# A change to a kernel

A Trainium2 kernel in raw Bass. Each change is traced through the code before it is run; then its result is given, and at the end why.

## The inputs

From the reference program:

~~~python
kernel_name = 'mk_vit_tower_d1_tok_img256_r4_82aa3e'
~~~

The reference program's inputs, by name, type and shape:

~~~text
x: float32 [2, 64, 64, 64]
L0_tok_conv1_w: float32 [16, 64]
L0_tok_conv1_b: float32 [16]
L0_tok_bn_gamma: float32 [16]
L0_tok_bn_beta: float32 [16]
L0_tok_bn_mean: float32 [16]
L0_tok_bn_var: float32 [16]
L0_tok_conv2_w: float32 [9, 16]
L0_tok_conv2_b: float32 [9]
L0_attn_edge_index: int32 [2, 16384]
L0_attn_Wq: float32 [64, 64]
L0_attn_bq: float32 [64]
L0_attn_Wk: float32 [64, 64]
L0_attn_bk: float32 [64]
L0_attn_Wv: float32 [64, 64]
L0_attn_bv: float32 [64]
L0_attn_Wo: float32 [64, 64]
L0_attn_bo: float32 [64]
L0_attn_gamma: float32 [64]
L0_attn_beta: float32 [64]
L0_ffn_Wr: float32 [64, 8]
L0_ffn_br: float32 [8]
L0_ffn_W1: float32 [8, 64, 128]
L0_ffn_b1: float32 [8, 128]
L0_ffn_W2: float32 [8, 128, 64]
L0_ffn_b2: float32 [8, 64]
L0_ffn_gamma: float32 [64]
L0_ffn_beta: float32 [64]
~~~

## The kernel

This version passes the check below. Parts that the changes do not touch are left out, as marked.

~~~python
from contextlib import ExitStack
import concourse.bass as bass
from concourse import mybir
ALU = mybir.AluOpType
ACT = mybir.ActivationFunctionType
AX = mybir.AxisListType.X
F32 = mybir.dt.float32
BF16 = mybir.dt.bfloat16
FP16 = mybir.dt.float16
I32 = mybir.dt.int32
U32 = mybir.dt.uint32
P = 128
# ... lines 13 to 18 left out
):
    B, C, IH, IW = x.shape
    CR = conv1_w.shape[0]
    KK = conv2_w.shape[0]
    D = IW
    N = C * IH
    EDGES = edge_index.shape[1]
    NODES = 512
    H = 8
    DH = D // H
    HEADS = B * H
    NE, _, HID = W1.shape
    TOPK = 2
    CAPACITY = float(-(-B * N * 5 // (4 * NE)))
    TILE = 512
    TILES = N // TILE
# ... lines 35 to 37 left out
    CHUNKS = EDGES // P
    GROUP = 16
# ... lines 40 to 42 left out
    Q_PART = [0, 0, 1, 1, 0, 2, 1, 2]
    K_PART = [0, 1, 0, 1, 2, 0, 2, 1]
    MAXROW = DH * len(Q_PART)
    KROWS = MAXROW + 3
    HPR = HEADS // 2
    MB = NODES // P
    with ExitStack() as ctx:
        def sb(name, shape, dt=F32):
            return ctx.enter_context(nc.sbuf_tensor(name, shape, dt))
        def sem(name):
            return ctx.enter_context(nc.semaphore(name))
# ... lines 54 to 57 left out
        q_stack = region_a[:, :].bitcast(BF16).rearrange("p (h n) -> p h n", h=HEADS)
        k_stack = region_b[:, :].bitcast(BF16).rearrange("p (h n) -> p h n", h=HEADS)
# ... lines 60 to 71 left out
        probs = region_c[:, 0:3 * 8 * TILE].rearrange("p (r g m n) -> p r g m n", r=3, g=4, m=2)
        pv_sb = region_c[:, QK0:QK0 + 2 * TILE].rearrange("p (q n) -> p q n", q=2)
# ... lines 74 to 94 left out
        mask_t = sb("mask_t", [P, MB, NODES], BF16)
        mask_n = sb("mask_n", [P, MB, NODES], BF16)
# ... lines 97 to 103 left out
        id_f = sb("id_f", [P, P])
        id_b = sb("id_b", [P, P], BF16)
# ... lines 106 to 108 left out
        sel_v = sb("sel_v", [P, D])
        sel_d = sb("sel_d", [P, D])
# ... lines 111 to 113 left out
        bn_col = sb("bn_col", [B * CR, 5])
        bn_tmp = sb("bn_tmp", [B * CR, 4])
# ... lines 116 to 127 left out
        ones_b = sb("ones_b", [HEADS * MB, 2, P], BF16)
        edge_ncol = sb("edge_ncol", [P, CHUNKS])
        edge_nval = sb("edge_nval", [P, CHUNKS])
        zb = sb("zb", [P, 4])
        sq = sb("sq", [P, 2, TILE])
# ... lines 133 to 141 stand in the diff
        rt = sb("rt", [B, 96])
        rt_idx = sb("rt_idx", [B, 8], U32)
        eye2 = sb("eye2", [B, B])
        ones2 = sb("ones2", [B, P])
# ... lines 146 to 149 left out
        w2_sel = sb("w2_sel", [P, B * TOPK, D])
        w2_mean = sb("w2_mean", [P, B * TOPK])
        w2_c = sb("w2_c", [P, B * TOPK, D])
        b1_sel = sb("b1_sel", [P, B * TOPK])
        b2_sel = sb("b2_sel", [P, TOPK])
        b2_mix = sb("b2_mix", [P, 1])
        c3b = sb("c3b", [P, 1])
# ... lines 157 to 211 stand in the diff
        def scalar_chunks(c):
            return sum(by_scalar(k) for k in range(c + 1))
        def head_of(u, hp, g):
            return 8 * u + 2 * g + hp
        BATCHES = [range(0, 4), range(4, TILES)]
# ... lines 217 to 225 left out
        def _(sp):
            sp.dma_start(edges[:, :, :], edge_index.rearrange("r (p c) -> p r c", p=P)).then_inc(S["edges_in"], 16)
            sp.wait_ge(S["zeroed"], 1)
            for b in range(B):
                sp.dma_start(w1_bd[C * b:C * b + C, CR * b:CR * b + CR],
# ... lines 231 to 238 stand in the diff
                             x[b].rearrange("c h w -> (c h) w").rearrange("(t p) w -> p t w", p=P))\
                    .then_inc(S["xtok_in"], 16)
            for n, w in enumerate((Wq, Wk, Wv, Wo)):
                for b in range(B):
                    sp.dma_start(qkvo[D * b:D * b + D, n, D * b:D * b + D], w).then_inc(S["weights_in"], 16)
            for n, v in enumerate((bq, bk, bv, bo, attn_gamma, attn_beta, ffn_gamma, ffn_beta)):
                sp.dma_start(cols[:, n:n + 1], cols_of(v, [[0, B], [1, D], [1, 1]])).then_inc(S["weights_in"], 16)
            sp.dma_start(bv_bc[:, :], cols_of(bv, [[0, P], [0, B], [1, D]])).then_inc(S["weights_in"], 16)
            sp.dma_start(wr_st[:, :], cols_of(Wr, [[0, B], [NE, D], [1, NE]])).then_inc(S["weights_in"], 16)
            sp.dma_start(br_bc[:, :], cols_of(br, [[0, B], [1, NE]])).then_inc(S["weights_in"], 16)
            sp.wait_ge(S["late_consts"], 1)
            sp.wait_ge(S["conv1_done"], TILES)
            for n in range(MAXROW, KROWS):
                sp.dma_start(q_stack[n:n + 1, :, :], ones_b[:, 0, :]).then_inc(S["stacks_in"], 16)
            sp.wait_ge(S["turned"], TILES)
            for n in range(MAXROW, KROWS):
                sp.dma_start(k_stack[n:n + 1, :, :], ones_b[:, 1, :]).then_inc(S["stacks_in"], 16)
            sp.wait_ge(S["qk_split"], 1)
            for n in range(3):
                sp.dma_start(part_dram[n].rearrange("q p n -> p q n"), qk_part[:, n, :, :]).then_inc(S["parts_out"], 16)
            sp.wait_ge(S["parts_out"], 48)
            for u in range(len(Q_PART)):
# ... lines 261 to 269 stand in the diff
                e = expert_of(sp, n)
                sp.dma_start(w1_sel[o, n, :], W1[bass.ds(e, 1), :, :].rearrange("e d f -> (e d) f"))\
                    .then_inc(w1_in[n], 16)
            for t in range(TILES):
                if t in BATCHES[-1]:
                    sp.wait_ge(S["o_copied_late"], t - BATCHES[-1][0] + 1)
                else:
                    sp.wait_ge(S["o_copied"], t + 1)
                for b in range(B):
                    sp.dma_start(out[b].rearrange("(t p) d -> p t d", p=P)[:, 4 * t:4 * t + 4, :],
                                 o_tok[:, 4 * t:4 * t + 4, D * b:D * b + D]).then_inc(S["stored"], 16)
            sp.wait_ge(S["stored"], 16 * B * TILES)
        @block.gpsimd
        def _(pool):
            steps = [0]
            def then(ins):
                steps[0] += 1
                ins.then_inc(S["chain_g"], 1)
                pool.wait_ge(S["chain_g"], steps[0])
            def diagonal(view, base, pattern):
                then(pool.affine_select(out=view, in_=view, compare_op=ALU.not_equal, fill=1.0, base=base,
                                        pattern=pattern, channel_multiplier=1))
# ... lines 292 to 310 left out
            pool.tensor_tensor(cent_m[:, :], id_f[:, :], mean_m[:, :], ALU.subtract).then_inc(S["consts_ready"], 1)
            then(pool.memset(ones_b[:, 0, :], 0.0))
            pool.memset(ones_b[:, 1, :], 1.0).then_inc(S["late_consts"], 1)
            vp = v_pad[:, :, :].rearrange("p m (g h o d) -> p m g h o d", h=2, o=4, d=DH)
            then(pool.memset(v_pad[:, :, :], 0.0))
            for m in range(MB):
                then(pool.memset(vp[:, m, :, 0, 1, :], 1.0))
                then(pool.memset(vp[:, m, :, 1, 3, :], 1.0))
            for m in (sel_v, sel_d, id_b, eye2, selb):
                then(pool.memset(m[:], 0.0))
            then(pool.memset(ones2[:, :], 1.0))
            diagonal(id_b[:, :], 0, [[-1, P]])
            diagonal(eye2[:, :], 0, [[-1, B]])
            for b in range(B):
                diagonal(selb[:, D * b:D * b + D], -b, [[0, D]])
            for m, off in ((sel_v, 0), (sel_d, DH)):
                diagonal(m[:, :].rearrange("p (g d) -> p g d", d=DH), -off, [[-2 * DH, D // DH], [-1, DH]])
            then(pool.memset(w1_sel[:, :, :], 0.0))
            pool.memset(msum[:, :], 0.0).then_inc(S["late_consts"], 1)
            for n in range(3 * TILES):
                pool.wait_ge(S["products"], n + 1)
                pool.tensor_tensor(prod[:, n % 4, 0, :], prod[:, n % 4, 0, :], prod[:, n % 4, 1, :], ALU.add)\
                    .then_inc(S["prod_half"], 1)
# ... lines 334 to 348 stand in the diff
                    .then_inc(S["b2_in"], 16)
            for t in range(TILES):
                pool.wait_ge(S["z3_ready"], t + 1)
                if t >= 4:
                    pool.wait_ge(S["var3_done"], t - 3)
                pool.tensor_tensor(sq3[:, t % 4, :], z3[:, tile_of(t)], z3[:, tile_of(t)], ALU.mult)\
                    .then_inc(S["sq3_ready"], 1)
        @block.vector
        def _(dve):
            steps = [0]
            def link(ins):
                steps[0] += 1
                ins.then_inc(S["chain_v"], 1)
                dve.wait_ge(S["chain_v"], steps[0])
# ... lines 363 to 365 left out
            for m in (id_f, mean_m, shift_m):
# ... lines 367 to 370 left out
            dve.wait_ge(S["edges_in"], 16)
# ... lines 372 to 374 left out
            nc.vector.tensor_scalar(edge_val[:, :], edge_hi[:, :], float(FIELD - 1), 1.0, ALU.mult, ALU.add)
            link(nc.vector.scalar_tensor_tensor(edge_col[:, :], edge_hi[:, :], -float(NODES // 2), edge_col[:, :],
                                                ALU.mult, ALU.add))
            nc.vector.tensor_scalar(edge_nval[:, :], edge_hi[:, :], -float(FIELD - 1), -1.0, ALU.mult, ALU.add)
            nc.vector.tensor_scalar(edge_ncol[:, :], edge_col[:, :], -1.0, None, ALU.mult).then_inc(S["edges_ready"], 1)
# ... lines 380 to 385 left out
            def onehots(chunks):
                for c in chunks:
                    k = c % GROUP
                    if c >= GROUP:
                        dve.wait_ge(S["chunk_counted"], c - GROUP + 1)
                    if not by_scalar(c):
                        nc.vector.tensor_scalar(col_hot[:, k, :], iota[:, 0:NODES // 2], edge_col[:, c:c + 1],
                                                edge_val[:, c:c + 1], ALU.is_equal, ALU.mult)
                    nc.vector.tensor_scalar(row_hot[:, k, :], iota[:, :], edge_row[:, c:c + 1], None, ALU.is_equal)\
# ... lines 395 to 408 stand in the diff
                nc.vector.tensor_tensor(
                    wd_t[:, w * n:w * n + w, :, :].rearrange("p t b k -> p t (b k)"),
                    ps[:, 4 + n, 0:w * B * KK].rearrange("p (t m) -> p t m", m=B * KK),
                    bass.AP(c2b_bc, 0, [[B * KK, P], [0, w], [1, B * KK]]), ALU.add).then_inc(S["wd_ready"], 1)
            dve.wait_ge(S["weights_in"], 16 * WEIGHT_DMAS)
            link(nc.vector.tensor_reduce(wo_mean[:, :], qkvo[:, 3, :], AX, ALU.add))
            nc.vector.tensor_copy(ccols[:, 0:1], cols[:, 3:4])
            nc.vector.tensor_copy(ccols[:, 2:3], cols[:, 7:8])
            link(nc.vector.tensor_scalar(wo_mean[:, :], wo_mean[:, :], 1.0 / D, None, ALU.mult))
            for b in range(B):
                o = slice(D * b, D * b + D)
                nc.vector.tensor_scalar(wo_c[o, o], qkvo[o, 3, o], wo_mean[o, 0:1], None, ALU.subtract)
            nc.vector.tensor_tensor(ccols[:, 1:2], cols[:, 5:6], cols[:, 7:8], ALU.add).then_inc(S["woc_ready"], 1)
            def weights(part):
# ... lines 423 to 432 left out
            def product(n):
# ... lines 434 to 436 left out
                nc.vector.tensor_tensor(
# ... lines 438 to 440 left out
                    ALU.mult).then_inc(S["products"], 1)
            def norm1(t):
                dve.wait_ge(S["rstd_ready"], t + 1)
                nc.vector.scalar_tensor_tensor(a1[:, tile_of(t)], ps[:, 2, :], zb[:, 2:3],
                                               rstd[:, t % 2, :], ALU.add, ALU.mult).then_inc(S["a1_ready"], 1)
            def split_qk(part):
# ... lines 447 to 458 left out
                elif part == 3:
# ... lines 460 to 464 left out
                    for hp in range(2):
                        nc.vector.tensor_tensor(vp[:, :, :, hp, 2 * hp, :], vs[:, :, :, hp, :],
                                                bass.AP(bv_bc, hp * DH, [[P, P], [0, MB], [2 * DH, HPR], [1, DH]]),
                                                ALU.add).then_inc(S["vpad_ready"], 1)
            def decode_mask():
                merge(GROUPS - 1)
                dve.wait_ge(S["counts_merged"], GROUPS)
                link(nc.vector.tensor_scalar(cnt, cnt_acc, FIELD - 1, None, ALU.bitwise_and))
                nc.vector.tensor_scalar(mask_t[:, 0:2, :], cnt.rearrange("p (a n) -> p a n", a=2),
                                        0.0, MASKED, ALU.is_equal, ALU.mult).then_inc(S["mask_ready"], 1)
                nc.vector.tensor_scalar(mask_t[:, 2:4, :], cnt_acc.rearrange("p (a n) -> p a n", a=2),
                                        float(FIELD), MASKED, ALU.is_lt, ALU.mult).then_inc(S["mask_ready"], 1)
            dve.wait_ge(S["wds_ready"], 6)
            dve.wait_ge(S["x_ready"], TILES)
            for s in range(TILES + 1):
                for j in range(3):
                    n = 3 * s + j
                    if s < TILES:
                        product(n)
                    if j == 0 and s >= 2:
                        norm1(s - 2)
                    if s < TILES:
                        onehots(beside_product(n))
# ... lines 488 to 494 stand in the diff
                dve.wait_ge(S["zr_ready"], k + 1)
                link(nc.vector.scalar_tensor_tensor(tnorm[:, 0, :], ps[:, norm_bank(k), :], zb[:, 1:2] if t == 0 else zb[:, 0:1],
                                                    rstd[:, 0, :], ALU.add, ALU.mult))
                nc.vector.scalar_tensor_tensor(h1[:, tile_of(t)], tnorm[:, 0, :], cols[:, 4:5], hb[:, tile_of(t)],
                                               ALU.mult, ALU.add).then_inc(S["h1_ready"], 1)
            def norm2(k):
                t = (k + 1) % TILES
                dve.wait_ge(S["r2_ready"], k + 1)
                link(nc.vector.scalar_tensor_tensor(a2[:, tile_of(t)], ps[:, norm_bank(k), :], zb[:, 3:4], rstd[:, 1, :],
                                                    ALU.add, ALU.mult))
                nc.vector.tensor_reduce(a2_sum[:, t:t + 1], a2[:, tile_of(t)], AX, ALU.add).then_inc(S["a2_ready"], 1)
            def norms(kind, k):
                if kind == "v":
# ... lines 508 to 529 stand in the diff
                link(nc.vector.reciprocal(att[o, :], ps[d, 6 + u, :]))
                nc.vector.tensor_tensor(att[o, :], ps[o, 6 + u, :], att[o, :], ALU.mult).then_inc(S["att_ready"], 1)
# ... lines 532 to 540 stand in the diff
                    attended(0)
            norm_z(LAST - 2)
            take_pv(1)
            attended(1)
            for kind, k in BEHIND:
                norms(kind, k)
            dve.wait_ge(S["a2_ready"], TILES)
            link(nc.vector.tensor_reduce(mcol[:, :], a2_sum[:, :], AX, ALU.add))
            nc.vector.tensor_copy(msum[0:D, 0:1], mcol[0:D, :])
            nc.vector.tensor_copy(msum[D:P, 1:2], mcol[D:P, :]).then_inc(S["ms_ready"], 1)
            lg, e1, rw, ld, v8 = (rt[:, 8 * k:8 * k + 8] for k in range(5))
            sc = [rt[:, 48 + k:49 + k] for k in range(8)]
            def softmax(src, tmp, dst, s_max, s_sum, turn):
                link(nc.vector.tensor_reduce(s_max, src, AX, ALU.max))
                nc.vector.tensor_scalar(s_max, s_max, -1.0, None, ALU.mult).then_inc(S["rt_step"], 1)
                dve.wait_ge(S["rt_exp"], turn)
                link(nc.vector.tensor_reduce(s_sum, tmp, AX, ALU.add))
                link(nc.vector.reciprocal(s_sum, s_sum))
                return nc.vector.tensor_scalar(dst, tmp, s_sum, None, ALU.mult)
# ... lines 560 to 571 left out
            nc.vector.tensor_scalar(sc[4], v8[:, 0:1], -1.0, None, ALU.mult).then_inc(S["rt_step"], 1)
# ... lines 573 to 582 left out
            dve.wait_ge(S["w2_in"], 16 * B * TOPK)
            link(nc.vector.tensor_reduce(w2_mean[:, :], w2_sel[:, :, :], AX, ALU.add))
            link(nc.vector.tensor_scalar(w2_mean[:, :], w2_mean[:, :], 1.0 / D, None, ALU.mult))
            for n in range(B * TOPK):
                last = nc.vector.tensor_scalar(w2_c[:, n, :], w2_sel[:, n, :], w2_mean[:, n:n + 1], wb4[:, n:n + 1],
                                               ALU.subtract, ALU.mult)
            last.then_inc(S["w2c_ready"], 1)
            dve.wait_ge(S["b2_in"], 16 * B * TOPK)
            link(nc.vector.tensor_tensor(b2_sel[:, :], b2_sel[:, :], wcol[:, :], ALU.mult))
            nc.vector.tensor_reduce(b2_mix[:, :], b2_sel[:, :], AX, ALU.add).then_inc(S["b2m_ready"], 1)
# ... lines 593 to 599 left out
            def finish(t):
                dve.wait_ge(S["r3_ready"], t + 1)
                link(nc.vector.tensor_tensor(tnorm[:, t % 2, :], z3[:, tile_of(t)], rstd3[:, t % 4, :], ALU.mult))
                nc.vector.scalar_tensor_tensor(h1[:, tile_of(t)], tnorm[:, t % 2, :], cols[:, 6:7], h1[:, tile_of(t)],
                                               ALU.mult, ALU.add).then_inc(S["o_ready"], 1)
# ... lines 605 to 613 left out
            for n, t in enumerate(late):
                mix(t)
                if n < len(early):
                    give(early[n])
            for t in late:
                finish(t)
# ... lines 620 to 625 stand in the diff
                ins.then_inc(S["chain_a"], 1)
                act.wait_ge(S["chain_a"], steps[0])
            def hot_columns(chunks):
                for c in chunks:
                    if by_scalar(c):
                        k, n = c % GROUP, scalar_chunks(c)
                        act.wait_ge(S["chunk_counted"], c - GROUP + 1)
                        if n > 2:
                            act.wait_ge(S["cols_hot"], n - 2)
                        nc.scalar.activation(hot_tmp[:, n % 2, :], iota[:, 0:NODES // 2], ACT.Square,
                                             bias=edge_ncol[:, c:c + 1]).then_inc(S["hot_squared"], 1)
                        act.wait_ge(S["hot_squared"], n)
# ... lines 638 to 644 stand in the diff
                act.wait_ge(S["chunk_counted"], GROUP * (g + 1))
                if g >= 1:
                    act.wait_ge(S["counts_merged"], g)
# ... lines 648 to 650 left out
            for t in range(TILES):
                act.wait_ge(S["conv1_done"], t + 1)
                nc.scalar.activation(y_relu[:, tile_of(t)], ps[0:B * CR, 4 + t % 2, :], ACT.Relu,
                                     bias=bn_tmp[:, 3:4], scale=bn_tmp[:, 2:3]).then_inc(S["relu_done"], 1)
            copy_counts(0)
            xp = x_pad.rearrange("p (c h) -> p c h", h=PAD)
            for t in range(TILES):
# ... lines 658 to 668 left out
            def rsqrt(src, ln, dst, var_sem, n, out_sem):
                act.wait_ge(S[var_sem], n)
                link(nc.scalar.activation(ln, src, ACT.Ln, bias=EPS))
                nc.scalar.activation(dst, ln, ACT.Exp, scale=-0.5).then_inc(S[out_sem], 1)
            act.wait_ge(S["woc_ready"], 1)
            act.wait_ge(S["edges_ready"], 1)
            act.wait_ge(S["iota_ready"], 1)
            hot_columns(beside_product(0))
            for s in range(TILES + 1):
                for j in range(3):
# ... lines 679 to 694 left out
                    if s >= 1 and j == 2:
                        t = s - 1
                        if t >= 2:
                            act.wait_ge(S["a1_ready"], t - 1)
# ... lines 699 to 704 left out
                if s == TILES:
                    for n in range(MB):
                        act.wait_ge(S["mask_turned"], n + 1)
                        nc.scalar.activation(mask_n[:, n, :], ps[:, 6 + n % 2, 0:256].bitcast(BF16), ACT.Copy)\
                            .then_inc(S["mask_n_ready"], 1)
            def z_square(k):
# ... lines 711 to 713 left out
                nc.scalar.activation(sq[:, 0, :], ps[:, norm_bank(k), :], ACT.Square, bias=zb[:, 1:2] if k == LAST else zb[:, 0:1])\
# ... lines 715 to 725 left out
            def c_rsqrt(k):
                if k >= 1:
                    act.wait_ge(S["a2_ready"], k)
                    act.wait_ge(S["r2_ready"], k)
# ... lines 730 to 750 stand in the diff
                act.wait_ge(S["rt_step"], turn + 1)
                nc.scalar.activation(rt[:, 8:16], rt[:, 0:8], ACT.Exp, bias=rt[:, 48 + 2 * turn:49 + 2 * turn])\
                    .then_inc(S["rt_exp"], 1)
            act.wait_ge(S["rt_step"], 3)
            nc.scalar.activation(rt[:, 56:58], rt[:, 32:34], ACT.Exp, bias=rt[:, 52:53]).then_inc(S["rt_exp"], 1)
# ... lines 756 to 763 stand in the diff
                for n in range(B * TOPK):
                    act.wait_ge(S["up_done"], B * TOPK * t + n + 1)
                    if t >= 2:
                        act.wait_ge(S["down_done"], t - 1)
                    nc.scalar.activation(hid[:, t % 2, n, :], ps[:, n, :], ACT.Gelu, bias=b1_sel[:, n:n + 1])\
# ... lines 769 to 785 left out
        def _(pe):
            def count(chunks):
                for c in chunks:
                    g, k = c // GROUP, c % GROUP
                    if k == 0 and g >= 2:
                        pe.wait_ge(S["counts_copied"], g - 1)
                    pe.wait_ge(S["onehot"], c + 1)
                    if by_scalar(c):
                        pe.wait_ge(S["cols_hot"], scalar_chunks(c))
                    for j in range(2):
# ... lines 796 to 802 stand in the diff
                if t >= 2:
# ... lines 804 to 810 stand in the diff
                last = pe.matmul(ps[:, 4 + n, B * KK * k:B * KK * k + B * KK], y_relu[:, P * t:P * t + P], c2_bd[:, :],
                                 start=True, stop=True)
                if k == 15:
                    last.then_inc(S["conv2_done"], 1)
            pe.wait_ge(S["xtok_in"], 32)
            pe.wait_ge(S["ident_ready"], 1)
            for t in range(4 * TILES):
                if t % 4 == 0 and t >= 16:
                    pe.wait_ge(S["x_ready"], t // 4 - 3)
                last = pe.transpose(ps[:, (t // 4) % 4, P * (t % 4):P * (t % 4) + P], x_tok[:, t, :], id_f[:, :])
                if t % 4 == 3:
                    last.then_inc(S["turned"], 1)
            pe.wait_ge(S["wd_ready"], 2)
            pe.wait_ge(S["consts_ready"], 1)
            pe.wait_ge(S["x_ready"], TILES)
            for j in range(3):
                for h2 in range(2):
                    n = 2 * j + h2
                    for b in range(B):
                        last = pe.matmul(
# ... lines 831 to 834 left out
                    last.then_inc(S["regrouped"], 1)
            pe.wait_ge(S["woc_ready"], 1)
            pe.transpose(ps[:, 3, 0:P], qkvo[:, 2, :], id_f[:, :]).then_inc(S["wvt_done"], 1)
# ... lines 838 to 846 left out
            for s in range(TILES + 1):
                if 2 <= s < TILES:
                    if s == QKV_STEP + 1:
                        pe.wait_ge(S["qk_ready"], 2)
                    elif s == QKV_STEP + 2:
                        pe.wait_ge(S["vpad_ready"], 2)
                    else:
                        pe.wait_ge(S["hb_ready"], s - 1)
                for j in range(3):
# ... lines 856 to 863 left out
                    if s >= 1 and j == 0:
# ... lines 865 to 867 left out
                        else:
                            pe.wait_ge(S["a1_ready"], t)
# ... lines 870 to 879 left out
                    if s == QKV_STEP and j == 2:
                        pe.wait_ge(S["a1_ready"], 1)
# ... lines 882 to 885 left out
                    if s == QKV_STEP + 1 and j == 0:
                        for m in range(MB):
                            last = pe.matmul(ps[:, 0, P * m:P * m + P], a1[:, P * m:P * m + P], qkvo[:, 2, :],
                                             start=True, stop=True)
                        last.then_inc(S["qkv_done"], 1)
                if s == TILES:
                    pe.wait_ge(S["mask_diag"], MB)
                    pe.wait_ge(S["late_consts"], 2)
                    for n in range(MB):
                        if n >= 2:
                            pe.wait_ge(S["mask_n_ready"], n - 1)
                        for m in range(MB):
                            last = pe.transpose(ps[:, 6 + n % 2, 64 * m:64 * m + 64].bitcast(BF16),
                                                mask_t[:, m, P * n:P * n + P], id_b[:, :])
                        last.then_inc(S["mask_turned"], 1)
            def z_project(k):
                t, bank = (k + 1) % TILES, norm_bank(k)
                if 1 <= k < LAST - 1:
                    pe.wait_ge(S["a2_ready"], k)
                if t == 0:
                    pe.matmul(ps[:, bank, :], cent_m[:, :], a1[:, tile_of(t)], start=True, stop=False)
                    pe.wait_ge(S["att_ready"], B)
                    pe.matmul(ps[:, bank, :], wo_c[:, :], att, start=False, stop=True).then_inc(S["z_done"], 1)
                else:
                    pe.matmul(ps[:, bank, :], m3[:, :], a1[:, tile_of(t)], start=True, stop=True)\
                        .then_inc(S["z_done"], 1)
            def z_var(k):
                pe.wait_ge(S["zsq_ready"], k + 1)
                if 1 <= k < LAST - 1:
# ... lines 915 to 917 left out
            def c_project(k):
                pe.wait_ge(S["h1_ready"], k + 1)
                pe.matmul(ps[:, norm_bank(k), :], cent_m[:, :], h1[:, tile_of((k + 1) % TILES)], start=True, stop=True)\
                    .then_inc(S["c1_done"], 1)
            def c_var(k):
                pe.wait_ge(S["c1sq_ready"], k + 1)
                pe.wait_ge(S["zr_ready"], k + 1)
                pe.matmul(ps[:, norm_bank(k) + 1, :], mean_m[:, :], sq[:, 1, :], start=True, stop=True)\
# ... lines 926 to 954 stand in the diff
                        last = pe.matmul(ps[32 * g:32 * g + 32, 6 + u, :],
                                         v_pad[:, 2 * half + m, 32 * head:32 * head + 32], probs[:, r % 3, g, m, :],
# ... lines 957 to 991 stand in the diff
            for kind, k in BEFORE_GATHER:
                norms(kind, k)
            gather(1)
            for kind, k in BEHIND:
                norms(kind, k)
# ... lines 997 to 1011 left out
            def down(t):
# ... lines 1013 to 1015 left out
                for s in range(TOPK):
                    for b in range(B):
                        last = pe.matmul(ps[D * b:D * b + D, 4 + t % 2, :], w2_c[:, b * TOPK + s, :],
                                         hid[:, t % 2, b * TOPK + s, :], start=(s == 0), stop=(s == TOPK - 1),
                                         skip_group_check=True)
                last.then_inc(S["down_done"], 1)
            def var3(t):
# ... lines 1023 to 1025 left out
                if t in BATCHES[-1]:
                    pe.wait_ge(S["gelu_done"], B * TOPK * TILES)
                pe.matmul(ps[:, var3_bank(t), :], mean_m[:, :], sq3[:, t % 4, :], start=True, stop=True)\
                    .then_inc(S["var3_done"], 1)
            def turn_back(t):
# ... lines 1031 to 1037 left out
                for k in range(4):
                    last = pe.transpose(ps[:, 6 + t % 2, P * k:P * k + P], h1[:, TILE * t + P * k:TILE * t + P * k + P],
                                        id_f[:, :])
                last.then_inc(S["o_turned"], 1)
# ... lines 1042 to 1067 left out
def kernel(**inputs):
# ... lines 1069 to 1074 left out
    for name in _INS:
        a = _np.ascontiguousarray(inputs[name])
        arrays[f"in_{name}_dram"] = a
        args.append(nc.dram_tensor(f"in_{name}_dram", a.shape, _mybir.dt.from_np(a.dtype), kind="ExternalInput").ap())
    for i, (shape, dtype) in enumerate(_OUTS):
        dt = _mybir.dt.from_np(_np.dtype(dtype))
        args.append(nc.dram_tensor(f"out_{i}_dram", shape, dt, kind="ExternalOutput").ap())
# ... lines 1082 to 1086 left out
~~~

## The check

Each version is built for the chip and then run in the instruction-level simulator with its race detector on. The run must end, and the outputs must be finite and agree with the reference within bounds. A version can fail by a data race, a semaphore race, a deadlock, NaN or inf, wrong values, a read of memory that it has not written, or a refusal by the build. The simulator fills memory that was never written with NaN and refuses most reads of bytes that still belong to an earlier tile.

## Change 1, to the kernel above

~~~diff
--- before.py
+++ after.py
@@ -133,9 +133,9 @@
         lnv = sb("lnv", [P, 2, TILE])
         rstd = sb("rstd", [P, 2, TILE])
         nmax = sb("nmax", [P, HEADS, MB])
-        nm = sb("nm", [HEADS * MB, P])
-        nm_res = sb("nm_res", [HEADS * MB, P])
-        nm_part = sb("nm_part", [HEADS * MB, 3, P], BF16)
+        nm = sb("nm", [H * MB, P])
+        nm_res = sb("nm_res", [H * MB, P])
+        nm_part = sb("nm_part", [H * MB, 3, P], BF16)
         a2_sum = sb("a2_sum", [P, TILES])
         msum = sb("msum", [P, 2])
         mcol = sb("mcol", [P, 1])
@@ -157,55 +157,63 @@
         ps = ctx.enter_context(nc.psum_tensor("ps", [P, 8, TILE], F32))
         part_dram = nc.dram_tensor("part_dram", (3, 2, P, TILE), BF16, kind="Internal").ap()
         names = """zeroed chain_v chain_a chain_g iota_ready ident_ready consts_ready late_consts
-            edges_in edges_ready xchan_in xtok_in conv_in weights_in
+            edges_in edges_ready xchan_in xtok_in conv_in bn_in weights_in
             onehot hot_squared cols_hot chunk_counted counts_copied counts_merged mask_ready mask_diag mask_turned mask_n_ready
             bn_exp bn_ready conv1_done relu_done conv2_done wd_ready regrouped wds_ready turned x_ready
             woc_ready wvt_done wvt_ready m3_done m3_ready
             products prod_half prod_added prod_used hb_ready cent_done sq_ready var_done rstd_ready a1_ready
             qkv_done qk_ready qk_split parts_out stacks_in vpad_ready
-            s_done s_maxed nmax_turned nm_split nm_in
+            s_done s_maxed nmax_turned nm_split
             st_done exp_done pv_used pv_copied normed_sums gathered att_ready
             z_done zsq_ready zvar_done zr_ready h1_ready c1_done c1sq_ready var2_done r2_ready a2_ready
             ms_ready lg_done rt_step rt_exp rt_pe w_bc_done topw idx_ready b1_in b2_in w2_in w2c_ready b2m_ready c3_done c3_ready
             up_done gelu_done down_done z3_ready sq3_ready var3_done r3_ready o_ready o_turned o_copied o_copied_late stored""".split()
         S = {n: sem(n) for n in names}
+        nm_in = [sem(f"nm_in_{u}") for u in range(B)]
         w1_in = [sem(f"w1_in_{n}") for n in range(B * TOPK)]
         def cols_of(dram, pattern):
             return bass.AP(dram.tensor, dram.offset, pattern)
         def tile_of(t):
             return slice(TILE * t, TILE * t + TILE)
-        CONV_DMAS = 2 * B + 6
+        CONV_DMAS = 2 * B + 1
         WEIGHT_DMAS = 4 * B + 8 + 3
         STACK_DMAS = 2 * (len(Q_PART) + KROWS - MAXROW)
         SLOTS = [(kind, k) for k in range(TILES) for kind in "zvcw"]
         ROUNDS = [(u, hp, half) for u in range(2) for hp in range(2) for half in range(2)]
-        def beside(steps, slots, every, lag=0):
+        def beside(steps, slots, lag=0):
             plan = []
-            for n in range(steps):
-                k = n - lag - every // 2
-                if k >= 0 and k % every == 0 and k // every < len(slots):
-                    plan.append(("norm", slots[k // every]))
-                plan.append(("step", n))
+            for n, step in enumerate(steps):
+                plan.append(step)
+                plan += [("norm", slot) for k, slot in enumerate(slots)
+                         if n == 2 + k * (len(steps) - 4) // len(slots) + lag]
             return plan
-        S_SLOTS, S_EVERY = 8, 7
-        MIDDLE = [("z", S_SLOTS // 4), ("v", S_SLOTS // 4)]
-        T_SLOTS, T_EVERY = 10, 6
-        PLAN_S = (HEADS * MB, SLOTS[0:S_SLOTS], S_EVERY)
-        PLAN_T = (HEADS * MB, SLOTS[S_SLOTS + 2:S_SLOTS + 2 + T_SLOTS], T_EVERY)
-        assert S_SLOTS + 2 + T_SLOTS == 4 * (TILES - 3)
-        S_BANKS = 4
+        PAIRS = HEADS * MB // 2
+        WIDE = PAIRS // 2 + 4
+        NARROW_T = 2 * (PAIRS - WIDE)
+        STEPS = [("maxima", p) for p in range(PAIRS // 2 + 1)] + [("turn", 0)]
+        STEPS += [("maxima", p) for p in range(PAIRS // 2 + 1, WIDE)]
+        for p in range(WIDE, PAIRS):
+            STEPS += [("maxima", p)] + [("weights", 2 * (p - WIDE) + k) for k in range(2)]
+        STEPS += [("turn", 1)] + [("weights", n) for n in range(NARROW_T, 2 * PAIRS)]
+        PLAN = (STEPS, SLOTS[0:4 * (TILES - 3)])
+        def maxima_bank(p):
+            return 4 if p % 2 == 0 and p < WIDE else 2
+        def weights_bank(n):
+            return 4 + n % 2 if n < NARROW_T else 2 + n % 4
         PV_STEP, GATHER_STEP = HEADS * MB // 2 + 6, HEADS * MB // 2 + 12
         LAST = TILES - 1
         BEFORE_PV = [("z", LAST - 2), ("v", LAST - 2)]
         BEFORE_GATHER = [("c", LAST - 2)]
-        BEHIND = [("z", LAST - 1), ("w", LAST - 2), ("v", LAST - 1), ("z", LAST), ("c", LAST - 1), ("v", LAST),
-                  ("w", LAST - 1), ("c", LAST), ("w", LAST)]
+        BEHIND = [("z", LAST - 1), ("w", LAST - 2), ("v", LAST - 1), ("z", LAST), ("v", LAST), ("c", LAST - 1),
+                  ("c", LAST), ("w", LAST), ("w", LAST - 1)]
         def norm_bank(k):
             return {LAST - 1: 2, LAST: 4}.get(k, 0)
-        EARLY = 24
+        FIRST, EARLY = 4, 24
+        COUNT_STEPS = 3 * TILES - 4
+        MASK_STEP = COUNT_STEPS + 1
         def beside_product(n):
             def bound(m):
-                return min(CHUNKS, EARLY + (CHUNKS - EARLY) * m // (3 * TILES - 1))
+                return min(CHUNKS, EARLY + (CHUNKS - EARLY) * m // COUNT_STEPS)
             return range(bound(n), bound(n + 1))
         def by_scalar(c):
             return c >= EARLY and c % 2 == 1
@@ -231,8 +239,6 @@
                              conv1_w.rearrange("o c -> c o")).then_inc(S["conv_in"], 16)
                 sp.dma_start(c2_bd[CR * b:CR * b + CR, KK * b:KK * b + KK],
                              conv2_w.rearrange("k o -> o k")).then_inc(S["conv_in"], 16)
-            for n, v in enumerate((conv1_b, bn_gamma, bn_beta, bn_mean, bn_var)):
-                sp.dma_start(bn_col[:, n:n + 1], cols_of(v, [[0, B], [1, CR], [1, 1]])).then_inc(S["conv_in"], 16)
             sp.dma_start(c2b_bc[:, :], cols_of(conv2_b, [[0, P], [0, B], [1, KK]])).then_inc(S["conv_in"], 16)
             for b in range(B):
                 sp.dma_start(x_tok.rearrange("p t (b d) -> p t b d", b=B)[:, :, b, :],
@@ -261,9 +267,11 @@
                 for which, stack, part in ((0, q_stack, Q_PART[u]), (1, k_stack, K_PART[u])):
                     sp.dma_start(stack[DH * u:DH * u + DH, :, :],
                                  part_dram[part, which].rearrange("(h d) n -> d h n", d=DH)).then_inc(S["stacks_in"], 16)
-            sp.wait_ge(S["nm_split"], 1)
-            for n in range(3):
-                sp.dma_start(q_stack[MAXROW + n:MAXROW + n + 1, :, :], nm_part[:, n, :]).then_inc(S["nm_in"], 16)
+            for u in range(B):
+                sp.wait_ge(S["nm_split"], u + 1)
+                for n in range(3):
+                    sp.dma_start(q_stack[MAXROW + n:MAXROW + n + 1, H * u:H * u + H, :], nm_part[:, n, :])\
+                        .then_inc(nm_in[u], 16)
             sp.wait_ge(S["idx_ready"], 1)
             for n in range(B * TOPK):
                 o = slice(D * (n // TOPK), D * (n // TOPK) + D)
@@ -334,15 +342,17 @@
                 pool.wait_ge(S["prod_half"], n + 1)
                 pool.tensor_tensor(prod[:, n % 4, 0, :], prod[:, n % 4, 0, :], prod[:, n % 4, 2, :], ALU.add)\
                     .then_inc(S["prod_added"], 1)
-            pool.wait_ge(S["mask_ready"], 2)
-            for m in range(MB):
-                pool.affine_select(out=mask_t[:, m, :], in_=mask_t[:, m, :], compare_op=ALU.not_equal, fill=0.0,
-                                   base=P * m, pattern=[[-1, NODES]], channel_multiplier=1)\
-                    .then_inc(S["mask_diag"], 1)
+                if n == MASK_STEP + 1:
+                    pool.wait_ge(S["mask_ready"], 2)
+                    for m in range(MB):
+                        pool.affine_select(out=mask_t[:, m, :], in_=mask_t[:, m, :], compare_op=ALU.not_equal, fill=0.0,
+                                           base=P * m, pattern=[[-1, NODES]], channel_multiplier=1)\
+                            .then_inc(S["mask_diag"], 1)
             pool.wait_ge(S["idx_ready"], 1)
             experts = [expert_of(pool, n) for n in range(B * TOPK)]
             for n, e in enumerate(experts):
-                pool.dma_start(b1_sel[:, n:n + 1], b1[bass.ds(e, 1), :].rearrange("e f -> f e")).then_inc(S["b1_in"], 16)
+                pool.dma_start(w2_sel[:, n, :], W2[bass.ds(e, 1), :, :].rearrange("e f d -> (e f) d"))\
+                    .then_inc(S["w2_in"], 16)
             for n, e in enumerate(experts):
                 o = slice(D * (n // TOPK), D * (n // TOPK) + D)
                 pool.dma_start(b2_sel[o, n % TOPK:n % TOPK + 1], b2[bass.ds(e, 1), :].rearrange("e d -> d e"))\
@@ -395,14 +405,15 @@
                         .then_inc(S["onehot"], 1)
                     if k == GROUP // 2 and c >= GROUP:
                         merge(c // GROUP - 1)
-            onehots(range(0, EARLY // 3))
-            dve.wait_ge(S["conv_in"], 16 * CONV_DMAS)
+            onehots(range(0, FIRST))
+            dve.wait_ge(S["bn_in"], 16 * 5)
             dve.wait_ge(S["bn_exp"], 1)
             link(nc.vector.tensor_tensor(bn_tmp[:, 2:3], bn_col[:, 1:2], bn_tmp[:, 1:2], ALU.mult))
             link(nc.vector.tensor_tensor(bn_tmp[:, 0:1], bn_col[:, 0:1], bn_col[:, 3:4], ALU.subtract))
             nc.vector.scalar_tensor_tensor(bn_tmp[:, 3:4], bn_tmp[:, 0:1], bn_tmp[:, 2:3], bn_col[:, 2:3],
                                            ALU.mult, ALU.add).then_inc(S["bn_ready"], 1)
-            onehots(range(EARLY // 3, EARLY))
+            onehots(range(FIRST, EARLY))
+            dve.wait_ge(S["conv_in"], 16 * CONV_DMAS)
             for n in range(2):
                 dve.wait_ge(S["conv2_done"], n + 1)
                 w = IH // 4
@@ -488,7 +499,8 @@
                     if s == 0 and j < 2:
                         weights(j)
                     split_qk(n - 3 * (QKV_STEP + 1))
-            decode_mask()
+                    if n == MASK_STEP:
+                        decode_mask()
             norm1(TILES - 1)
             def norm_z(k):
                 t = (k + 1) % TILES
@@ -508,22 +520,16 @@
                     norm_z(k)
                 if kind == "w":
                     norm2(k)
-            for what, n in beside(*PLAN_S, lag=3):
-                if what == "norm":
-                    norms(*n)
-                    continue
-                dve.wait_ge(S["s_done"], n + 1)
-                nc.vector.tensor_reduce(nmax[:, n // MB, n % MB:n % MB + 1], ps[:, 2 + n % S_BANKS, :], AX, ALU.max)\
-                    .then_inc(S["s_maxed"], 1)
-            dve.wait_ge(S["nmax_turned"], 1)
-            link(nc.vector.tensor_scalar(nm[:, :], ps[0:HEADS * MB, 6, 0:P], -1.0, None, ALU.mult))
-            link(nc.vector.tensor_copy(nm_part[:, 0, :], nm[:, :]))
-            link(nc.vector.tensor_tensor(nm_res[:, :], nm[:, :], nm_part[:, 0, :], ALU.subtract))
-            link(nc.vector.tensor_copy(nm_part[:, 1, :], nm_res[:, :]))
-            link(nc.vector.tensor_tensor(nm[:, :], nm_res[:, :], nm_part[:, 1, :], ALU.subtract))
-            nc.vector.tensor_copy(nm_part[:, 2, :], nm[:, :]).then_inc(S["nm_split"], 1)
-            for kind, k in MIDDLE:
-                norms(kind, k)
+            def split_maxima(u):
+                dve.wait_ge(S["nmax_turned"], u + 1)
+                if u >= 1:
+                    dve.wait_ge(nm_in[u - 1], 48)
+                link(nc.vector.tensor_scalar(nm[:, :], ps[0:H * MB, 7, 0:P], -1.0, None, ALU.mult))
+                link(nc.vector.tensor_copy(nm_part[:, 0, :], nm[:, :]))
+                link(nc.vector.tensor_tensor(nm_res[:, :], nm[:, :], nm_part[:, 0, :], ALU.subtract))
+                link(nc.vector.tensor_copy(nm_part[:, 1, :], nm_res[:, :]))
+                link(nc.vector.tensor_tensor(nm[:, :], nm_res[:, :], nm_part[:, 1, :], ALU.subtract))
+                nc.vector.tensor_copy(nm_part[:, 2, :], nm[:, :]).then_inc(S["nm_split"], 1)
             def attended(u):
                 o, d = slice(D * u, D * u + D), slice(D * (1 - u), D * (1 - u) + D)
                 dve.wait_ge(S["gathered"], u + 1)
@@ -532,9 +538,16 @@
             def take_pv(u):
                 dve.wait_ge(S["pv_used"], len(ROUNDS) // B * (u + 1))
                 nc.vector.tensor_copy(pv_sb[:, u, :], ps[:, 6 + u, :]).then_inc(S["pv_copied"], 1)
-            for what, n in beside(*PLAN_T):
+            for what, n in beside(*PLAN, lag=2):
                 if what == "norm":
                     norms(*n)
+                elif what == "turn":
+                    split_maxima(n)
+                elif what == "maxima":
+                    h, nb = 2 * n // MB, 2 * n % MB
+                    dve.wait_ge(S["s_done"], n + 1)
+                    nc.vector.tensor_reduce(nmax[:, h, nb:nb + 2], ps[:, maxima_bank(n):maxima_bank(n) + 2, :], AX,
+                                            ALU.max).then_inc(S["s_maxed"], 1)
                 elif n == PV_STEP:
                     take_pv(0)
                 elif n == GATHER_STEP:
@@ -620,6 +633,8 @@
         @block.scalar
         def _(act):
             act.dma_start(x_chan, x.rearrange("b c h w -> (b c) (h w)")).then_inc(S["xchan_in"], 16)
+            for n, v in enumerate((conv1_b, bn_gamma, bn_beta, bn_mean, bn_var)):
+                act.dma_start(bn_col[:, n:n + 1], cols_of(v, [[0, B], [1, CR], [1, 1]])).then_inc(S["bn_in"], 16)
             steps = [0]
             def link(ins):
                 steps[0] += 1
@@ -638,7 +653,7 @@
                         nc.scalar.activation(col_hot[:, k, :], hot_tmp[:, n % 2, :], ACT.Relu, bias=edge_val[:, c:c + 1],
                                              scale=edge_nval[:, c:c + 1]).then_inc(S["cols_hot"], 1)
             nc.scalar.preload_act_table_set(NORM_SET)
-            act.wait_ge(S["conv_in"], 16 * CONV_DMAS)
+            act.wait_ge(S["bn_in"], 16 * 5)
             link(nc.scalar.activation(bn_tmp[:, 0:1], bn_col[:, 4:5], ACT.Ln, bias=EPS))
             nc.scalar.activation(bn_tmp[:, 1:2], bn_tmp[:, 0:1], ACT.Exp, scale=-0.5).then_inc(S["bn_exp"], 1)
             def copy_counts(g):
@@ -730,21 +745,16 @@
                 rsqrt(ps[:, norm_bank(k) + 1, :], lnv[:, 1, :], rstd[:, 1, :], "var2_done", k + 1, "r2_ready")
             def norms(kind, k):
                 {"z": z_square, "v": z_rsqrt, "c": c_square, "w": c_rsqrt}[kind](k)
-            for what, n in beside(*PLAN_S):
+            for what, n in beside(*PLAN):
                 if what == "norm":
                     norms(*n)
-            for kind, k in MIDDLE:
-                norms(kind, k)
-            for what, n in beside(*PLAN_T):
-                if what == "norm":
-                    norms(*n)
-                    continue
-                r, g, m = n // 8, n % 8 // 2, n % 2
-                act.wait_ge(S["st_done"], n + 1)
-                if r >= 3:
-                    act.wait_ge(S["pv_used"], r - 2)
-                nc.scalar.activation(probs[:, r % 3, g, m, :], ps[:, 2 + n % S_BANKS, :], ACT.Exp, scale=float(DH) ** -0.5)\
-                    .then_inc(S["exp_done"], 1)
+                elif what == "weights":
+                    r, g, m = n // 8, n % 8 // 2, n % 2
+                    act.wait_ge(S["st_done"], n + 1)
+                    if r >= 3:
+                        act.wait_ge(S["pv_used"], r - 2)
+                    nc.scalar.activation(probs[:, r % 3, g, m, :], ps[:, weights_bank(n), :], ACT.Exp,
+                                         scale=float(DH) ** -0.5).then_inc(S["exp_done"], 1)
             for kind, k in BEFORE_PV + BEFORE_GATHER + BEHIND:
                 norms(kind, k)
             for turn in range(2):
@@ -756,8 +766,7 @@
             act.wait_ge(S["idx_ready"], 1)
             for n in range(B * TOPK):
                 e = expert_of(act, n)
-                act.dma_start(w2_sel[:, n, :], W2[bass.ds(e, 1), :, :].rearrange("e f d -> (e f) d"))\
-                    .then_inc(S["w2_in"], 16)
+                act.dma_start(b1_sel[:, n:n + 1], b1[bass.ds(e, 1), :].rearrange("e f -> f e")).then_inc(S["b1_in"], 16)
             nc.scalar.preload_act_table(ACT.Gelu)
             act.wait_ge(S["b1_in"], 16 * B * TOPK)
             def gelu(t):
@@ -796,7 +805,7 @@
                         last = pe.matmul(ps[:, 6 - 2 * (g % 2) + j, :], col_hot[:, k, P * j:P * j + P], row_hot[:, k, :],
                                          start=(k == 0), stop=(k == GROUP - 1))
                     last.then_inc(S["chunk_counted"], 1)
-            count(range(0, EARLY // 3))
+            count(range(0, FIRST))
             pe.wait_ge(S["xchan_in"], 16)
             pe.wait_ge(S["conv_in"], 16 * CONV_DMAS)
             for t in range(TILES):
@@ -804,7 +813,7 @@
                     pe.wait_ge(S["relu_done"], t - 1)
                 pe.matmul(ps[0:B * CR, 4 + t % 2, :], w1_bd[:, :], x_chan[:, tile_of(t)],
                           start=True, stop=True).then_inc(S["conv1_done"], 1)
-            count(range(EARLY // 3, GROUP))
+            count(range(FIRST, GROUP))
             pe.wait_ge(S["relu_done"], TILES)
             for t in range(IH // 2):
                 n, k = t // 16, t % 16
@@ -926,29 +935,34 @@
                     .then_inc(S["var2_done"], 1)
             def norms(kind, k):
                 {"z": z_project, "v": z_var, "c": c_project, "w": c_var}[kind](k)
-            pe.wait_ge(S["a1_ready"], TILES)
-            pe.wait_ge(S["mask_n_ready"], MB)
-            pe.wait_ge(S["stacks_in"], 16 * STACK_DMAS)
-            for what, n in beside(*PLAN_S):
-                if what == "norm":
-                    norms(*n)
-                    continue
-                h, nb = n // MB, n % MB
-                if n >= S_BANKS:
-                    pe.wait_ge(S["s_maxed"], n - S_BANKS + 1)
-                pe.matmul(ps[:, 2 + n % S_BANKS, :], q_stack[0:KROWS, h, P * nb:P * nb + P], k_stack[0:KROWS, h, :],
-                          start=True, stop=False)
-                pe.matmul(ps[:, 2 + n % S_BANKS, :], id_b[:, :], mask_n[:, nb, :], start=False, stop=True)\
-                    .then_inc(S["s_done"], 1)
-            pe.wait_ge(S["s_maxed"], HEADS * MB)
-            pe.wait_ge(S["vpad_ready"], 2)
-            pe.transpose(ps[0:HEADS * MB, 6, 0:P], nmax[:, :, :].rearrange("p h m -> p (h m)"), id_f[:, :])\
-                .then_inc(S["nmax_turned"], 1)
+            def scores(p):
+                if p == 1:
+                    pe.wait_ge(S["a1_ready"], TILES)
+                elif 2 <= p < WIDE:
+                    pe.wait_ge(S["s_maxed"], p - 1)
+                elif p >= WIDE:
+                    pe.wait_ge(S["s_maxed"], p)
+                for n in range(2 * p, 2 * p + 2):
+                    h, nb, bank = n // MB, n % MB, maxima_bank(p) + n % 2
+                    pe.matmul(ps[:, bank, :], q_stack[0:KROWS, h, P * nb:P * nb + P], k_stack[0:KROWS, h, :],
+                              start=True, stop=False)
+                    last = pe.matmul(ps[:, bank, :], id_b[:, :], mask_n[:, nb, :], start=False, stop=True)
+                last.then_inc(S["s_done"], 1)
+            def turn_maxima(u):
+                pe.wait_ge(S["s_maxed"], PAIRS // B * (u + 1))
+                pe.transpose(ps[0:H * MB, 7, 0:P], nmax[:, H * u:H * u + H, :].rearrange("p h m -> p (h m)"), id_f[:, :])\
+                    .then_inc(S["nmax_turned"], 1)
+            def gather(u):
+                pe.wait_ge(S["pv_copied"], u + 1)
+                o, d = slice(D * u, D * u + D), slice(D * (1 - u), D * (1 - u) + D)
+                pe.matmul(ps[d, 6 + u, :], sel_d[:, :], pv_sb[:, u, :], start=True, stop=True, skip_group_check=True)
+                pe.matmul(ps[o, 6 + u, :], sel_v[:, :], pv_sb[:, u, :], start=True, stop=True, skip_group_check=True)\
+                    .then_inc(S["gathered"], 1)
             def weigh(r):
                 u, hp, half = ROUNDS[r]
                 pe.wait_ge(S["exp_done"], 8 * (r + 1))
-                if r == 0:
-                    pe.wait_ge(S["nm_split"], 1)
+                if r % 4 == 0:
+                    pe.wait_ge(S["nm_split"], u + 1)
                 for m in range(2):
                     for g in range(4):
                         head = head_of(u, hp, g)
@@ -957,35 +971,35 @@
                                          start=(hp == 0 and half == 0 and m == 0), stop=(hp == 1 and half == 1 and m == 1),
                                          skip_group_check=True)
                 last.then_inc(S["pv_used"], 1)
-            for kind, k in MIDDLE:
-                norms(kind, k)
-            def gather(u):
-                pe.wait_ge(S["pv_copied"], u + 1)
-                o, d = slice(D * u, D * u + D), slice(D * (1 - u), D * (1 - u) + D)
-                pe.matmul(ps[d, 6 + u, :], sel_d[:, :], pv_sb[:, u, :], start=True, stop=True, skip_group_check=True)
-                pe.matmul(ps[o, 6 + u, :], sel_v[:, :], pv_sb[:, u, :], start=True, stop=True, skip_group_check=True)\
-                    .then_inc(S["gathered"], 1)
-            first = True
-            for what, n in beside(*PLAN_T):
-                if what == "norm":
-                    norms(*n)
-                    continue
-                if first:
-                    pe.wait_ge(S["nm_in"], 48)
-                    first = False
+            def turned_scores(n):
                 r, g, m = n // 8, n % 8 // 2, n % 2
                 u, hp, half = ROUNDS[r]
                 head = head_of(u, hp, g)
-                if n >= S_BANKS:
-                    pe.wait_ge(S["exp_done"], n - S_BANKS + 1)
+                if n % (PAIRS) == 0:
+                    pe.wait_ge(nm_in[u], 48)
+                if n == 0:
+                    pe.wait_ge(S["s_maxed"], WIDE - 1)
+                if n == NARROW_T:
+                    pe.wait_ge(S["s_maxed"], PAIRS)
+                if 2 <= n < NARROW_T:
+                    pe.wait_ge(S["exp_done"], n - 1)
+                if n >= NARROW_T:
+                    pe.wait_ge(S["exp_done"], n - 3)
                 o = slice(P * (2 * half + m), P * (2 * half + m) + P)
-                pe.matmul(ps[:, 2 + n % S_BANKS, :], k_stack[0:KROWS, head, o], q_stack[0:KROWS, head, :], start=True, stop=False)
-                pe.matmul(ps[:, 2 + n % S_BANKS, :], id_b[:, :], mask_t[:, 2 * half + m, :], start=False, stop=True)\
+                pe.matmul(ps[:, weights_bank(n), :], k_stack[0:KROWS, head, o], q_stack[0:KROWS, head, :],
+                          start=True, stop=False)
+                pe.matmul(ps[:, weights_bank(n), :], id_b[:, :], mask_t[:, 2 * half + m, :], start=False, stop=True)\
                     .then_inc(S["st_done"], 1)
                 if n % 8 == 3 and r >= 1:
                     weigh(r - 1)
                 if n == PV_STEP + 3:
                     gather(0)
+            pe.wait_ge(S["mask_n_ready"], MB)
+            pe.wait_ge(S["stacks_in"], 16 * STACK_DMAS)
+            pe.wait_ge(S["vpad_ready"], 2)
+            for what, n in beside(*PLAN):
+                {"norm": lambda slot: norms(*slot), "maxima": scores, "turn": turn_maxima,
+                 "weights": turned_scores}[what](n)
             for kind, k in BEFORE_PV:
                 norms(kind, k)
             weigh(len(ROUNDS) - 1)
~~~

### Trace

1. Hunks, in order.
   - nm, nm_res and nm_part shrink to [H*MB, ...].
   - Semaphores: `bn_in` is added, `nm_in` becomes one per half, and CONV_DMAS falls from 2B+6 to 2B+1.
   - Plans: a single PLAN, new `maxima_bank`/`weights_bank`, a reordered BEHIND, and FIRST, COUNT_STEPS and MASK_STEP.
   - SP: the bn loads are removed, and the q_stack row DMAs are done per half.
   - Pool: the mask diagonal moves inside the product loop, and W2 loads replace b1 loads.
   - Vector: first one-hots, the bn wait, `decode_mask` at MASK_STEP, `split_maxima`, and two-bank maxima.
   - Scalar: bn DMAs, the merged plan, and b1 loads.
   - PE: `scores`, `turn_maxima`, `gather`, and `turned_scores`.

2. Sizes. With two samples, H = 8 and P = 128: D = 64, DH = 8, HEADS = 16, MB = 4. IH = 64 follows from conv2_done reaching 2 over `range(IH // 2)` with k == 15. TILES = 8 and LAST = 7 (C = 64, from the 128 partitions of w1_bd). PAIRS = 32, WIDE = 20, NARROW_T = 24.

3. bn loads. Does each wait match its count? conv_in gets 2 DMAs per b plus c2b_bc, which is 5 = 2B+1. bn_in gets 5 DMAs, and both readers wait for 80. c2b_bc is read after the conv_in wait, which now follows the one-hots. This closes.

4. nm halves. `turn_maxima(0)` waits for s_maxed 16, so pairs 0..15 (heads 0..7) are reduced, and it writes ps[0:32, 7, 0:128]. The SP DMA then writes q_stack heads 0..7 while PE reads head 8 (p = 16, 2*16//4 = 8) and above. The second half rewrites nm_part only after `dve.wait_ge(nm_in[u - 1], 48)`. Turned scores n = 0 and n = 32 wait for nm_in[0] and nm_in[1]. Separate semaphores keep the two groups of DMAs from filling each other's count. This closes.

5. Maxima banks.
   - Pair 0 uses banks 4,5, pair 1 uses 2,3, and pair 2 uses 4,5 after s_maxed 1.
   - Pair 19 uses 2,3 after s_maxed 18, so pair 17 has been read.
   - Pair 20 uses 2,3 after s_maxed 20, so pair 19 has been read. Pair 31 waits for 31.
   - Banks 2,3 held norm1 data. Pair 1 waits for a1_ready TILES, which closes that.

6. Weights banks.
   - n = 0 uses bank 4, last used by pair 18; `wait_ge(S["s_maxed"], WIDE - 1)` is 19.
   - n = 2 needs exp 0, and exp_done 1 gives it. n = 23 waits for 22, covering exp 21.
   - n = 24 uses bank 2 after s_maxed 32. n = 26 uses bank 4, last used by n = 22, and waits for 23. n = 63 waits for 60, covering n = 59.
   - Scalar reads `weights_bank(n)`, so the banks agree.

7. Bank 7. `turn_maxima(1)` comes after s_maxed 32. That is later on Vector than `split_maxima(0)`, whose read of the bank is linked. PV round 4 writes bank 7 after nm_split 2. Take, gather and attended fall at n = 38, 41 and 44, after `weigh(3)` at n = 35. This closes.

8. Does the merged plan cycle? There are 98 steps and 20 slots, with slot k after step 2 + 94k//20 on PE and Scalar and two later on Vector. PE z_project(1) is after step 20 and needs a2_ready 1, from Vector after step 18. z_project(4) is after 77 and needs Vector after 74. c_project(0) is after 11 and needs Vector after 8. c_project(4) is after 86 and needs Vector after 83. Pair 20, at step 21, needs Vector's step 20. No cycle appears. The tail holds z5, v5 and c5, then BEHIND.

9. decode_mask at n = 21. COUNT_STEPS = 20, so `beside_product(19)` ends at CHUNKS and all one-hots are issued before step 21. Pool waits for mask_ready at n = 22, having added product 22. The Scalar line that copies the last count group is left out, so that ordering is not settled here.

10. The new BEHIND order is z6, w5, v6, z7, v7, c6, c7, **w7, w6**. Do the counted waits of kind "w" survive w7 coming before w6? On Scalar, "w" is `c_rsqrt(k)`:
    `act.wait_ge(S["a2_ready"], k)` and `act.wait_ge(S["r2_ready"], k)`, then `rsqrt(..., "var2_done", k + 1, "r2_ready")`.
    The earlier increments of r2_ready come from w0..w4 in PLAN (20 slots, k = 0..4) and w5 in BEHIND. That is six.

11. At w7, Scalar waits for a2_ready >= 7 and r2_ready >= 7. r2_ready is incremented only by `c_rsqrt`, on this same engine, and the seventh increment belongs to this call or to w6 behind it. The value stays at 6. a2_ready is incremented only by `norm2`, also six times so far. Vector's next one, norm2(7), waits for `r2_ready` 8. Can anything else raise either? No printed line does, and `c_rsqrt` is printed whole. Both waits are for ever.

12. Does PE escape? c_var(7) and c_var(6) can issue, taking var2_done to 8, but that feeds nobody past Scalar's wait. Vector stops in norm2(7), the router never gets msum, and SP never sees idx_ready.

13. W2 and b1 swap queues, each with its own semaphore and 4 DMAs. Pool and Scalar both wait for idx_ready first. This closes.

14. Weighing. The bank rotation and the nm halves hold in the printed lines. The swapped tail pair w7/w6 makes Scalar wait for its own later increment, on every schedule. The one unsettled place, the last count copy in step 9, would mostly show as a stall too. The forecast is a deadlock at Scalar's `c_rsqrt(7)`, with r2_ready and a2_ready at 6 against 7.

Verdict before the run: it deadlocks (chance of passing: 2 in 100).

### Result

The version deadlocked.

~~~text
DeadlockException: Deadlock detected!
simulate(): machine quiescent with 18 timeline(s) still parked — deadlock:
  core 0 I-1186: parked on SemWait { wait: SyncWait { sync_type: semaphore, id: 175, ant_name: Some("r2_ready"), wait_mode: sem_ge_imm, wait_value: Some(8), wait_reg: None }, receive_overhead_ns: 7 }
  core 0 I-120: parked on SemWait { wait: SyncWait { sync_type: semaphore, id: 184, ant_name: Some("idx_ready"), wait_mode: sem_ge_imm, wait_value: Some(1), wait_reg: None }, receive_overhead_ns: 0 }
  core 0 I-2044: parked on SemWait { wait: SyncWait { sync_type: semaphore, id: 174, ant_name: Some("var2_done"), wait_mode: sem_ge_imm, wait_value: Some(7), wait_reg: None }, receive_overhead_ns: 8 }
[cut]
~~~

## Trying a fix

Step 10 finds w7 before w6 in `BEHIND`. The printed `r2_ready` 8 is Vector's `norm2(7)`. The `var2_done` 7 likely is Scalar's `c_square(7)`, guarding `sq[:, 1, :]`, so PE's `c_var(7)` starves before `c_var(6)`. Restoring w6, w7 also cures step 11's wait. The message is cut.

~~~diff
--- before.py
+++ after.py
@@ -206,5 +206,5 @@
         BEFORE_GATHER = [("c", LAST - 2)]
         BEHIND = [("z", LAST - 1), ("w", LAST - 2), ("v", LAST - 1), ("z", LAST), ("v", LAST), ("c", LAST - 1),
-                  ("c", LAST), ("w", LAST), ("w", LAST - 1)]
+                  ("c", LAST), ("w", LAST - 1), ("w", LAST)]
         def norm_bank(k):
             return {LAST - 1: 2, LAST: 4}.get(k, 0)
~~~

PE issues `c_project(7)` and then `c_var(6)`, which needs only Scalar's c6, so `var2_done` reaches 7 without `c_square(7)`. After w6, `r2_ready` and `a2_ready` reach 7 and w7 can run. v7 before c6 and c7 before w6 stay: banks 2,3 and 4,5 keep them apart. The risks are left-out waits in `c_square` and `z_var`, or a fault in the router and W2/b1 code that the stall hid; both look small. Chance of passing: 88 in 100.

The patched version passed the check.

The run confirms that the new tail order ends and passes the simulator's check; the patched version was not run on a chip. The patch cures the fault and adds no wait. It keeps v7 ahead of c6 and c7 ahead of w6, so nothing of the change but w7 before w6 is given up. The forecast's "needs only Scalar's c6" is false: `c_var(6)` also waits for `zr_ready` 7. The banks alone do not keep c7 and w6 apart either: `c_var(6)` reads the single `sq[:, 1, :]`, which the square of c7 rewrites, so that safety rests on a wait in `c_square(7)`. That wait is a guess at left-out lines.

## Why change 1 failed

The rule comes from the code: an increment that a counted wait needs must not itself depend, through any engine, on that wait having passed. If the same engine's progress raises the count, the raising step must stand ahead of the wait in its order. PE, Scalar and Vector all follow `BEHIND`, while their waits count in the order of k. The first block was likely the guard of the single `sq[:, 1, :]` in `c_square(7)`, and behind it stood the printed waits of `c_rsqrt(7)`.

Before the change the list ended with w6, c7, w7, so the counts rose with k. A chip would hang too (not run): the Trainium skill on debugging hangs lists unsatisfiable semaphore waits as a cause.

The trace in hindsight. Steps 10 and 11 decided it: they found the swapped pair, and the printed waits of `c_rsqrt(7)` are indeed unsatisfiable. That is however likely a second stop, behind the one reported. Step 12 is false: "c_var(7) and c_var(6) can issue, taking var2_done to 8". The message has a wait for `var2_done` 7 unmet, so it stayed at 6, and `c_var(7)` likely lacked `c1sq_ready` 8. Step 14's "deadlock at Scalar's `c_rsqrt(7)`" is likely false for the same reason: Scalar likely stopped one norm earlier, in `c_square(7)`, at a wait in left-out lines. Step 12's account of Vector, stopped in `norm2(7)`, holds. Step 9's open doubt over the last count copy is settled for the simulator by the patched version, which keeps that placement.

To carry over. When a shared schedule list is reordered, walk each engine's counted waits through the new order, including those that guard a single reused buffer such as `sq[:, 1, :]`, and start at the first moved entry.
